# A change to a kernel

A Trainium2 kernel in raw Bass. Each change is traced through the code before it is run; then its result is given, and at the end why.

## The inputs

From the reference program:

~~~python
kernel_name = 'mk_metaformer_d4_conv_nhwc384_r4_c60a18'
~~~

The reference program's inputs, by name, type and shape:

~~~text
x: float32 [16, 16, 16, 96]
L0_conv_Wqkv: float32 [96, 288]
L0_conv_bqkv: float32 [288]
L0_conv_Wm: float32 [96, 96]
L0_conv_bm: float32 [96]
L0_conv_rel_table: float32 [49, 3]
L0_ffn_W1: float32 [384, 96]
L0_ffn_b1: float32 [384]
L0_ffn_W2: float32 [96, 384]
L0_ffn_b2: float32 [96]
L1_conv_w_qkv: float32 [96, 288]
L1_conv_w_out: float32 [96, 96]
L1_conv_b_out: float32 [96]
L1_ffn_gate_w: float32 [96, 4]
L1_ffn_gate_b: float32 [4]
L1_ffn_w1: float32 [4, 96, 384]
L1_ffn_b1: float32 [4, 384]
L1_ffn_w2: float32 [4, 384, 96]
L1_ffn_b2: float32 [4, 96]
L2_conv_w_pw1: float32 [96, 192]
L2_conv_star_scale: float32 [1]
L2_conv_star_bias: float32 [1]
L2_conv_w1: float32 [2, 8, 24, 24]
L2_conv_b1: float32 [2, 8, 24]
L2_conv_w2: float32 [2, 8, 24, 24]
L2_conv_b2: float32 [2, 8, 24]
L2_conv_w_pw2: float32 [192, 96]
L2_ffn_gate_w: float32 [96, 4]
L2_ffn_gate_b: float32 [4]
L2_ffn_w1: float32 [4, 96, 384]
L2_ffn_b1: float32 [4, 384]
L2_ffn_w2: float32 [4, 384, 96]
L2_ffn_b2: float32 [4, 96]
L3_conv_pwconv1_w: float32 [96, 192]
L3_conv_act1_scale: float32 [1]
L3_conv_act1_bias: float32 [1]
L3_conv_fc1_w: float32 [96, 24]
L3_conv_mlp_scale: float32 [1]
L3_conv_mlp_bias: float32 [1]
L3_conv_fc2_w: float32 [24, 768]
L3_conv_complex_weights: float32 [14, 8, 4, 2]
L3_conv_pwconv2_w: float32 [192, 96]
L3_ffn_gate_w: float32 [96, 4]
L3_ffn_gate_b: float32 [4]
L3_ffn_w1: float32 [4, 96, 384]
L3_ffn_b1: float32 [4, 384]
L3_ffn_w2: float32 [4, 384, 96]
L3_ffn_b2: float32 [4, 96]
~~~

## The kernel

This version passes the check below. Parts that the changes do not touch are left out, as marked.

~~~python
import numpy as np
import concourse.bass as bass
from concourse import mybir
from contextlib import ExitStack
F32 = mybir.dt.float32
F32R = mybir.dt.float32r
ALU = mybir.AluOpType
ACT = mybir.ActivationFunctionType
AX = mybir.AxisListType
P = 128
IMGS, HW, C = 16, 16, 96
TOK = IMGS * HW * HW
TILES = TOK // P
GT = 4
GROUPS = TILES // GT
# ... lines 16 to 18 left out
HID, EXP = 384, 4
CH = HID // P
CK = EXP * CH
# ... lines 22 to 36 left out
def program(nc, a, out):
    ctx = ExitStack()
    with ctx:
# ... lines 40 to 43 left out
        PS = ctx.enter_context(nc.psum_tensor("PS", [P, 8, 512], F32))
        def bank(i, n=512, rows=P):
# ... lines 46 to 49 left out
        X = sb("X", [P, TILES * C])
# ... lines 51 to 107 left out
        M2 = [sb(f"M2_{i}", [P, CK, C]) for i in range(3)]
        B1 = [sb(f"B1_{i}", [P, CK]) for i in range(3)]
# ... lines 110 to 117 left out
        H = [sb(f"H{i}", [P, CK, GTOK]) for i in range(2)]
# ... lines 119 to 151 left out
        HA = hflat[0][:, 4352:4352 + GT * MED].rearrange("p (t m) -> p t m", t=GT)
        OF = [hflat[1][:, o:o + 1024].rearrange("p (c i n) -> p c i n", c=2, i=2) for o in (2304, 3840)]
        PF3 = hflat[1][:, 3456:3456 + 384].rearrange("p (i n) -> p i n", i=2)
        OU = hflat[1][:, 2304:2304 + 1152].rearrange("p (c i r n) -> p c i r n", c=2, i=2, r=2)
        PA = [hflat[1][:, o:o + HEADS * GTOK].rearrange("p (h t) -> p h t", h=HEADS) for o in (3072, 4608)]
        kT = hflat[0][:, 4608:4608 + HEADS * GTOK].rearrange("p (h t) -> p h t", h=HEADS)
        Y1 = [hflat[1][:, o:o + CH * FT * P].rearrange("p (c n) -> p c n", c=CH) for o in (0, CH * FT * P)]
        FX = hflat[0][:, CH * FT * P:CH * FT * P + FT * C].rearrange("p (t c) -> p t c", t=FT)
        FT_BANKS = (slice(0, 2), slice(5, 7))
        YH = hflat[0][:, 0:CH * FT * P].rearrange("p (c n) -> p c n", c=CH)
        EH = hflat[0][0:49, 0:16 * P].rearrange("p (j n) -> p j n", j=16)
        cwx = sb("cwx", [112, 2 * NF])
        RB = sb("RB", [112, 3, 2 * HF])
        CW = Y2[0:NF].rearrange("p t c -> p (t c)")[:, 0:8 * HF]
        CWS = sb("CWS", [P, 8 * HF], F32R)
        fc1 = sb("fc1", [C, 24])
        fc2 = sb("fc2", [24, NF * MED])
        msb = sb("msb", [24, 2])
        pl = sb("pl", [C, 2, 2])
        hr = sb("hr", [24, 2])
        hq = sb("hq", [24, 2])
        hh = sb("hh", [24, 2])
        lmx = sb("lmx", [C, 2, 2])
        lg = sb("lg", [C, NF, 2, 2])
        le = sb("le", [C, NF, 2, 2])
        lsum = sb("lsum", [C, 2, 2])
        lrc = sb("lrc", [C, 2, 2])
        RTm = sb("RTm", [C, 2, 2, NF])
        RT = [sb(f"RT{i}", [P, 4, C], F32R) for i in range(2)]
        MA = hflat[1][0:C, 0:1024].rearrange("p (q r n) -> p q r n", q=4, r=2)
        MB = hflat[1][0:C, 1152:2176].rearrange("p (q r n) -> p q r n", q=4, r=2)
        xin, x_first, watt, wffn, wmoe, wfft = (sem(n) for n in ("xin", "x_first", "watt", "wffn", "wmoe", "wfft"))
        ms_p, ms_v, ones_v, split_v = (sem(n) for n in ("ms_p", "ms_v", "ones_v", "split_v"))
        bias_pe, bias_v = sem("bias_pe"), sem("bias_v")
        wt_pe, wt_v, wm_s = sem("wt_pe"), sem("wt_v"), sem("wm_s")
        st_v, ag_p, xn_p = (sem(n) for n in ("st_v", "ag_p", "xn_p"))
        tp_pe, hi_a, lo_v, xt_used = (sem(n) for n in ("tp_pe", "hi_a", "lo_v", "xt_used"))
        xu = [sem(f"x_updated{i}") for i in range(8)]
        q_pe, k_pe, q_a, k_a, v_a, s_pe, sc_r, sc_a, mx_v, sub_v, exp_a = (
            sem(n) for n in ("q_pe", "k_pe", "q_a", "k_a", "v_a", "s_pe", "sc_r", "sc_a", "mx_v", "sub_v", "exp_a"))
        ptp_pe, pt_a, pt_v, tr_v, pv_pe, sum_v, rcp_v, nrm_v, ot_a, wo_pe = (
            sem(n) for n in ("ptp_pe", "pt_a", "pt_v", "tr_v", "pv_pe", "sum_v", "rcp_v", "nrm_v", "ot_a", "wo_pe"))
        ft_pe, fh_a, fl_v, fu_pe, y1_a, ab_v, gm1_v, gm2_v, g1_pe, g2_pe = (
            sem(n) for n in ("ft_pe", "fh_a", "fl_v", "fu_pe", "y1_a", "ab_v", "gm1_v", "gm2_v", "g1_pe", "g2_pe"))
        qs1_v, qs2_v = sem("qs1_v"), sem("qs2_v")
        fst_v, fag_p, fxn_p = (sem(n) for n in ("fst_v", "fag_p", "fxn_p"))
        cl_v, ge_a, fd_pe, y2_v = (sem(n) for n in ("cl_v", "ge_a", "fd_pe", "y2_v"))
        up_pe, gelu_a, dn_pe, gate_v, gexp_p, comb_v = (
            sem(n) for n in ("up_pe", "gelu_a", "dn_pe", "gate_v", "gexp_p", "comb_v"))
        part_v, row_d = sem("part_v"), sem("row_d")
        low_d = [sem(f"low_d{i}") for i in range(2)]
        h_pe, r_a, sq_a, h_v, dft_pe, xf_a, m1_pe, o1_a, m2_pe, z_a = (
            sem(n) for n in ("h_pe", "r_a", "sq_a", "h_v", "dft_pe", "xf_a", "m1_pe", "o1_a", "m2_pe", "z_a"))
        c_v, zx_p, o_v, fold_v, pp_pe, ps_a, id_pe = (sem(n) for n in ("c_v", "zx_p", "o_v", "fold_v", "pp_pe", "ps_a", "id_pe"))
        cw_pe, cw_a, w_pe, prod_v, y_p, pool_v, f1_pe, rt_a, rt_v, f2_pe, rt_pe, rt_x, le_a = (
            sem(n) for n in ("cw_pe", "cw_a", "w_pe", "prod_v", "y_p", "pool_v", "f1_pe", "rt_a", "rt_v", "f2_pe",
                             "rt_pe", "rt_x", "le_a"))
        cw_v, rt_h, sq2_a = sem("cw_v"), sem("rt_h"), sem("sq2_a")
        dc_a = sem("dc_a")
# ... lines 211 to 217 stand in the diff
        DB, IB = (0, 4, 6, 5), (3, 2)
        WB, SB3, PBK, CWB = (0, 1, 0, 1), (6, 4), 5, (0, 1, 2, 6)
        HB, B1B, B2B = ((1, 2), (4, 5)), (5, 0, 6, 4), (0, 4, 1, 2)
        def xt(g, t):
            return X[:, ds(g * (GT * C) + t * C, C)]
        def xg(g):
            return X[:, ds(g * (GT * C), GT * C)]
        def walk(eng, body, first, lo, hi, last):
            for g in range(first, lo):
                body(g, g % 2)
            with eng.Fori(0, (hi + 1 - lo) // 2) as pair:
                body(2 * pair + lo, lo % 2)
                body(2 * pair + (lo + 1), 1 - lo % 2)
            for g in range(hi + 1, last + 1):
                body(g, g % 2)
        def has(g, n, least=0, most=GROUPS - 1):
            return not isinstance(g, int) or least <= g + n <= most
        def after(eng, s, value):
            if not (isinstance(value, int) and value <= 0):
                eng.wait_ge(s, value)
        def scores(ka):
            if ka == 0:
                return PS[:, 3:4, 0:GT * HEADS * 32].rearrange("p b (u t h j) -> p (b u) t h j", u=2, t=2, h=HEADS)
            return PS[:, 3:5, 0:2 * HEADS * 64].rearrange("p u (t h j) -> p u t h j", t=2, h=HEADS)
        def attention_walk(eng, body):
            walk(eng, body, -2, 1, 4, GROUPS)
        def moe_walk(eng, body):
            walk(eng, body, -1, 1, 4, GROUPS - 1)
        def mixer_walk(eng, body, last=GROUPS - 1):
            walk(eng, body, -1, 1, 4, last)
        PREPS = {0: 7, 2: 9, 3: 9, 4: 9, 5: 9, 6: 9, 7: 7}
        EPS = {0: EPS_C, 2: EPS_C, 3: EPS_T, 4: EPS_C, 5: EPS_T, 6: EPS_C, 7: EPS_T}
        def eps_of(phase, n):
            return EPS[phase + 1] if isinstance(n, int) and n >= GROUPS else EPS[phase]
        @block.sync
        def _(sp):
            with nc.allow_non_contiguous_dma(reason="small weights"):
                n = TILES // 4
                for i in range(4):
                    sp.dma_start(X[:, i * n * C:(i + 1) * n * C].rearrange("p (i c) -> p i c", c=C),
                                 a["x"][i * n * P:(i + 1) * n * P, :].rearrange("(i p) c -> p i c", p=P))\
                      .then_inc(xin if i else x_first, 16)
                sp.dma_start(w1raw[:], a["L0_ffn_W1"].rearrange("(c p) i -> p c i", p=P)).then_inc(wffn, 16)
                sp.dma_start(w2raw[:], a["L0_ffn_W2"]).then_inc(wffn, 16)
                sp.dma_start(b1c[:], a["L0_ffn_b1"].rearrange("(c p) -> p c", p=P)).then_inc(wffn, 16)
                sp.dma_start(b2bc[:], a["L0_ffn_b2"].partition_broadcast(P)).then_inc(wffn, 16)
                def expert_rows(i):
                    sp.wait_ge(split_v, (4, EW[0] + 2, EW[1] + 2)[i])
                    sp.dma_start(raw[0:C, :].rearrange("c (e h) -> c e h", e=EXP),
                                 a[f"L{i + 1}_ffn_w1"].rearrange("e c h -> c e h")).then_inc(wm_s, 16)
                def low_rows(i):
                    sp.wait_ge(split_v, EW[i] + 2)
                    for r in range(3):
                        j, k = (x for x in range(3) if x != r)
                        for x, m in ((j, M1h[i]), (k, M1l[i])):
                            o = m[C:P].rearrange("p (t r n) -> p t r n", r=3, n=P)[:, :, r, :]
                            w = M1h[i][x * 32:x * 32 + 32].rearrange("p (t r n) -> p t r n", r=3, n=P)[:, :, r, :]
                            sp.dma_start(o.bitcast(F32), w.bitcast(F32)).then_inc(row_d, 16)
                def stack(e, g):
                    p = g % 2
                    sp.wait_ge(lo_v, 8 * (2 + 2 * e) + g + 1)
# ... lines 279 to 346 left out
                for g in range(2, GROUPS):
                    stack(0, g)
                low_rows(2)
                for e in range(1, 3):
                    for g in range(GROUPS):
                        stack(e, g)
            for g in range(GROUPS):
                sp.wait_ge(xu[7], g + 1)
                sp.dma_start(out[g * GTOK:(g + 1) * GTOK, :].rearrange("(i p) c -> p i c", p=P),
                             X[:, g * GT * C:(g + 1) * GT * C].rearrange("p (i c) -> p i c", c=C)).then_inc(stored, 16)
            sp.wait_ge(stored, 16 * GROUPS)
        @block.gpsimd
        def _(pool):
# ... lines 360 to 363 left out
            def normalise(m, eps, n, have, part, x, xn, turned, done):
# ... lines 365 to 377 left out
                after(pool, turned, m)
# ... lines 379 to 385 left out
            def prep(phase, k, n):
                x = xg(n - GROUPS if isinstance(n, int) and n >= GROUPS else n)
                normalise(8 * k + n, eps_of(phase, n), GT, st_v, ag_p, x, XN[:], tp_pe, xn_p)
            def attention(phase, k):
                def body(g, p):
                    if has(g, 3, 2, PREPS[phase]):
                        prep(phase, k, g + 3)
                attention_walk(pool, body)
            def moe(phase, k, e):
                def body(g, p):
                    b, n = 8 * e + g, 3 * (8 * e + g)
                    if has(g, 3, 2, PREPS[phase]):
                        prep(phase, k, g + 3)
                    if has(g, 0):
                        pool.wait_ge(gate_v, NGV * b + NGV)
                        after(pool, xu[phase], g)
# ... lines 402 to 411 left out
                    if has(g, 0):
# ... lines 413 to 415 left out
                        pool.tensor_tensor(x, x, GB[:, :, 0, :], ALU.add).then_inc(xu[phase], 1)
                moe_walk(pool, body)
            def mixer2(g, p):
                if has(g, 3, 2, PREPS[4]):
# ... lines 420 to 426 left out
            def mixer3(g, p):
# ... lines 428 to 439 left out
                if has(g, 3, 2, PREPS[6]):
# ... lines 441 to 462 left out
            mixer_walk(pool, mixer2, GROUPS)
            moe(5, 4, 1)
            mixer_walk(pool, mixer3, GROUPS)
            moe(7, 6, 2)
        @block.scalar
        def _(act):
# ... lines 469 to 482 left out
            def prep_hi(m, p, ups=None):
                act.wait_ge(tp_pe, m + 1)
                if ups is None:
                    after(act, xt_used, m - 1)
                else:
                    act.wait_ge(up_pe, ups)
                act.activation(XH[p][0:C, :], TB, ACT.Copy).then_inc(hi_a, 1)
            def ffn_hi(q):
                act.wait_ge(ft_pe, q + 1)
                act.activation(FH[0:C, :].rearrange("p (u n) -> p u n", u=2), PS[0:C, FT_BANKS[min(q, 1)], 0:3 * P], ACT.Copy)\
                   .then_inc(fh_a, 1)
            def attention(phase, ka):
                bs = 32 if ka == 0 else 64
                def body(g, p):
                    n, m = 8 * ka + g, 8 * ka + g
                    if ka == 0 and isinstance(g, int) and g == GROUPS - 1:
                        ffn_hi(0)
                    if has(g, 0) and ka == 1:
                        after(act, pv_pe, n)
                        for h in range(HEADS):
                            act.wait_ge(ptp_pe, 3 * g + h + 1)
                            act.activation(PT[:, h, :], bank(h), ACT.Copy).then_inc(pt_a, 1)
                    if has(g, 1):
                        act.wait_ge(sub_v, n + 2)
                        act.activation(SC[:, 0:GT * HEADS * bs], SC[:, 0:GT * HEADS * bs], ACT.Exp).then_inc(exp_a, 1)
                    if has(g, 0):
                        act.wait_ge(pv_pe, n + 1)
                        after(act, wo_pe, n)
                        act.activation(OT[0:C, :], bank(5, 512, C), ACT.Copy).then_inc(ot_a, 1)
                    if has(g, 2):
                        act.wait_ge(q_pe, n + 3)
                        after(act, s_pe, n + 2)
                        act.activation(qT[0:C, :], bank(0, 512, C), ACT.Copy, scale=QSCALE).then_inc(q_a, 1)
                        act.wait_ge(k_pe, n + 3)
                        for h in range(HEADS):
                            rows = slice(h * DH, (h + 1) * DH)
                            ins = act.activation(kT[rows, h, :], PS[rows, 1, :], ACT.Copy)
                        ins.then_inc(k_a, 1)
                    if has(g, 1):
                        act.wait_ge(xt_used, m + 2)
                        act.activation(V[:].rearrange("p t c -> p (t c)"), bank(2, GT * C), ACT.Copy).then_inc(v_a, 1)
                    if has(g, 3, 2, PREPS[phase]):
                        prep_hi(m + 3, 1 - p)
                attention_walk(act, body)
            prep_hi(0, 0)
            prep_hi(1, 1)
            attention(0, 0)
            for q in range(-1, FG):
                if 0 <= q + 1 < FG:
                    for j in range(6):
                        c, u = j // 2, j % 2
                        act.wait_ge(fu_pe, 6 * (q + 1) + j + 1)
                        after(act, ge_a, 3 * q)
                        act.activation(Y1[(q + 1) % 2][:, c, u * 3 * P:(u + 1) * 3 * P], bank(j % 3, 3 * P), ACT.Identity,
                                       bias=b1c[:, c:c + 1]).then_inc(y1_a, 1)
                if q + 2 < FG:
                    ffn_hi(q + 2)
                if 0 <= q + 1 < FG:
                    for c in range(CH):
                        act.wait_ge(cl_v, 3 * (q + 1) + c + 1)
                        after(act, fd_pe, 2 * (q + 1))
                        act.activation(YH[:, c, :], Y1[(q + 1) % 2][:, c, :], ACT.Gelu, scale=qs[:, 0:1]).then_inc(ge_a, 1)
            prep_hi(8, 0)
            prep_hi(9, 1)
# ... lines 547 to 553 stand in the diff
                def body(g, p):
                    if has(g, 1):
                        gelus(8 * e + g + 1, 1 - p, 0, 3)
                    if has(g, 2, 2, PREPS[phase]):
                        prep_hi(8 * k + g + 2, p, CK * (8 * e + g + 1))
                    if has(g, 1):
                        gelus(8 * e + g + 1, 1 - p, 3, CK)
                moe_walk(act, body)
            def mix_relu(kc, k, g):
                s = 8 * kc + g + 1
                if kc == 0:
                    after(act, h_v, 2 * s)
                act.wait_ge(h_pe, s + 1)
                for i in range(2):
                    if i == 1:
                        act.wait_ge(xt_used, 8 * k + g + 2)
                    ts = slice(2 * i, 2 * i + 2)
                    act.activation(R[kc][:, ts, :], bank(HB[kc][i], 2 * WID[kc]).rearrange("p (t m) -> p t m", t=2), ACT.Relu)\
                       .then_inc(r_a, 1)
            def mix_star(g, i):
                ts = slice(2 * i, 2 * i + 2)
                act.wait_ge(r_a, 2 * (8 + g + 1) + i + 1)
                act.activation(R[1][:, ts, :], R[1][:, ts, :], ACT.Square).then_inc(sq_a, 1)
                act.wait_ge(sq_a, 4 * g + 4 + 2 * i + 1)
                after(act, h_v, 2 * (8 + g + 1))
                act.activation(HH[1][:, ts, :], R[1][:, ts, :], ACT.Identity, bias=SBc[1][:, 1:2], scale=SBc[1][:, 0:1])\
                   .then_inc(sq_a, 1)
            def mix_spectrum(g, p):
                for n, j in enumerate(BY_IMAGE):
                    c, i = j // 2, j % 2
                    act.wait_ge(dft_pe, 4 * g + 4 + n + 1)
                    after(act, zx_p, 2 * g)
                    act.activation(XP[1 - p][:, c, i, :, :], bank(DB[j], 2 * FR).rearrange("p (r n) -> p r n", r=2), ACT.Copy,
                                   scale=SBc[0][:, 0:1]).then_inc(dc_a, 1)
                dc = XP[1 - p][:, :, :, 0, 0]
                act.wait_ge(dc_a, 4 * g + 8)
                act.activation(dc, dc, ACT.Identity, bias=SBc[0][:, 2:3]).then_inc(xf_a, 4)
            def mix_image(g, p, i):
                act.wait_ge(dft_pe, 4 * (8 + g + 1) + 2 * i + 2)
                after(act, prod_v, 8 * g)
                act.activation(XF[1 - p][:, :, :, i, :], bank(SB3[i], 512, C).rearrange("p (c r f) -> p c r f", c=2, r=2), ACT.Copy)\
                   .then_inc(xf_a, 2)
            def mix_out(kc, g):
                s = 8 * kc + g
                act.wait_ge(pp_pe, 2 * s + 2)
                after(act, id_pe, s)
                act.activation(PF3, PS[:, PBK, 0:4 * C].rearrange("p (i n) -> p i n", i=2), ACT.Copy).then_inc(ps_a, 2)
            def mixer2(g, p):
                if has(g, 1):
                    mix_relu(0, 3, g)
                if has(g, 2, 2, PREPS[4]):
                    prep_hi(24 + g + 2, p)
                if has(g, 0):
                    for j in range(4):
                        act.wait_ge(m1_pe, 4 * g + j + 1)
                        after(act, m2_pe, 4 * g)
                        act.activation(O1[:, j, :], bank(B1B[j], 2 * FR), ACT.Relu, bias=BB[0][:, j:j + 1]).then_inc(o1_a, 1)
                if has(g, 1):
                    for i in range(2):
# ... lines 613 to 626 left out
            mixer_walk(act, mixer2, GROUPS)
# ... lines 628 to 651 left out
            def mixer3(g, p):
# ... lines 653 to 657 left out
                if has(g, 2, 2, PREPS[6]):
# ... lines 659 to 671 left out
            mixer_walk(act, mixer3, GROUPS)
            moe(7, 6, 2)
        @block.vector
        def _(dve):
# ... lines 676 to 678 left out
            def halves(hi, lo, src, count):
                dve.tensor_copy(hi, src).then_inc(split_v, 1)
                dve.wait_ge(split_v, count + 1)
                dve.tensor_tensor(lo, src, hi.bitcast(F32), ALU.subtract).then_inc(split_v, 1)
            def prep_stats(m, n, prev, this):
                if isinstance(n, int) and n >= GROUPS:
                    dve.wait_ge(this, n - GROUPS + 1)
                    n = n - GROUPS
                elif isinstance(prev, tuple):
# ... lines 688 to 694 left out
            def prep_lo(m, p, pool=None):
                dve.wait_ge(hi_a, m + 1)
                dve.tensor_tensor(XL[p][0:C, :], TB, XH[p][0:C, :].bitcast(F32), ALU.subtract).then_inc(lo_v, 1)
                if pool is not None:
                    after(dve, f1_pe, pool - 1)
                    dve.tensor_reduce(pl[:, p, :], TB.rearrange("p (i n) -> p i n", i=2), AX.X, ALU.add).then_inc(pool_v, 1)
# ... lines 701 to 716 left out
            def attention(phase, ka, prev):
# ... lines 718 to 722 left out
                upd = xu[phase]
                def body(g, p):
                    n, m = 8 * ka + g, 8 * ka + g
                    if has(g, 3, 2, PREPS[phase]):
                        prep_stats(m + 3, g + 3, prev, upd)
                    if has(g, 2, 2, PREPS[phase]):
# ... lines 729 to 774 left out
                    if ka == 0 and isinstance(g, int):
                        if g == 5:
                            dve.wait_ge(xn_p, 8)
                            dve.wait_ge(xu[0], 2)
# ... lines 779 to 783 left out
                        if g == GROUPS - 1:
                            for j in range(6):
                                first_max(0, j)
                    if ka == 1 and isinstance(g, int) and g == GROUPS:
# ... lines 788 to 853 left out
            def zero_rows(e, buffers):
                dve.wait_ge(dn_pe, 4 * GROUPS * (e + 1))
# ... lines 856 to 872 left out
            dve.wait_ge(xu[0], GROUPS)
# ... lines 874 to 883 left out
            for q in range(-1, FG + 1):
# ... lines 885 to 896 left out
                if r >= 0:
# ... lines 898 to 900 left out
                    dve.scalar_tensor_tensor(x6(r), Y2[:], qs[:, 1:2], x6(r), ALU.mult, ALU.add).then_inc(xu[1], 1)
# ... lines 902 to 920 left out
                if output:
                    after(dve, xu[1], q)
                    for u in range(2):
                        dve.wait_ge(fd_pe, 2 * q + u + 1)
                        dve.tensor_tensor(Y2[:, 3 * u:3 * u + 3, :], bank(3 + u, 3 * C).rearrange("p (t c) -> p t c", t=3),
                                          b2bc[:].unsqueeze(1).to_broadcast([P, 3, C]), ALU.add).then_inc(y2_v, 1)
                    dve.wait_ge(y2_v, 3 * q + 2)
                    dve.tensor_reduce(am1[:, 1:2], Y2[:], AX.XY, ALU.max, apply_absolute_value=True).then_inc(gm2_v, 1)
                if FG - 2 <= q < FG:
                    dve.wait_ge(fxn_p, FG)
                    prep_stats(8 + q - (FG - 2), q - (FG - 2), (xu[1], 2), None)
            for i in range(2):
                prep_lo(8 + i, i)
            attention(2, 1, (xu[1], FG))
            def gating_head(b, m, b_layer):
                dve.wait_ge(xt_used, m + 1)
                dve.tensor_tensor(gs[:], GP.rearrange("p (t e) -> p t e", t=GT),
                                  GBr[b_layer][:].unsqueeze(1).to_broadcast([P, GT, 2 * EXP]), ALU.add).then_inc(gate_v, 1)
                dve.wait_ge(gate_v, NGV * b + 1)
                sc = gs[:, :, 0:EXP]
                dve.tensor_tensor(sc, sc, gs[:, :, EXP:], ALU.add).then_inc(gate_v, 1)
                dve.wait_ge(gate_v, NGV * b + 2)
                dve.tensor_reduce(smx[:], sc, AX.X, ALU.max).then_inc(gate_v, 1)
                dve.wait_ge(gate_v, NGV * b + 3)
                dve.tensor_tensor(dl[:], sc, smx[:].unsqueeze(2).to_broadcast([P, GT, EXP]), ALU.subtract).then_inc(gate_v, 1)
            def gating_tail(b):
                exr = ex[:].unsqueeze(3).to_broadcast([P, GT, EXP, EXP])
                exc = ex[:].unsqueeze(2).to_broadcast([P, GT, EXP, EXP])
                dve.wait_ge(gexp_p, b + 1)
                dve.tensor_tensor(cg[:], exc, exr, ALU.is_gt)
                dve.tensor_tensor(ce[:], exc, exr, ALU.is_ge)
                dve.tensor_reduce(s0[:], ex[:], AX.X, ALU.add).then_inc(gate_v, 1)
                dve.wait_ge(gate_v, NGV * b + 5)
                dve.tensor_tensor(cg[:], cg[:], tie[:, 0, :, :].unsqueeze(1).to_broadcast([P, GT, EXP, EXP]), ALU.mult)
                dve.tensor_tensor(ce[:], ce[:], tie[:, 1, :, :].unsqueeze(1).to_broadcast([P, GT, EXP, EXP]), ALU.mult)\
                   .then_inc(gate_v, 1)
                dve.wait_ge(gate_v, NGV * b + 6)
                dve.tensor_tensor(cg[:], cg[:], ce[:], ALU.add).then_inc(gate_v, 1)
                dve.wait_ge(gate_v, NGV * b + 7)
                dve.tensor_reduce(rk[:], cg[:], AX.X, ALU.add).then_inc(gate_v, 1)
                dve.wait_ge(gate_v, NGV * b + 8)
                dve.scalar_tensor_tensor(me[:], rk[:], 2.0, ex[:], ALU.is_lt, ALU.mult).then_inc(gate_v, 1)
                dve.wait_ge(gate_v, NGV * b + 9)
                dve.tensor_reduce(s1[:], me[:], AX.X, ALU.add).then_inc(gate_v, 1)
                dve.wait_ge(gate_v, NGV * b + 10)
                dve.scalar_tensor_tensor(s1[:], s0[:], 1e-9, s1[:], ALU.mult, ALU.add).then_inc(gate_v, 1)
                dve.wait_ge(gate_v, NGV * b + 11)
                dve.reciprocal(s0[:], s1[:]).then_inc(gate_v, 1)
                dve.wait_ge(gate_v, NGV * b + 12)
                dve.tensor_tensor(G[:], me[:], s0[:].unsqueeze(2).to_broadcast([P, GT, EXP]), ALU.mult).then_inc(gate_v, 1)
                dve.wait_ge(gate_v, NGV * b + 13)
            def combine(b, g, t):
                dve.wait_ge(dn_pe, 4 * b + t + 1)
                for e in range(EXP):
                    if e > 0:
                        dve.wait_ge(part_v, 3 * (4 * b + t) + e)
                    ins = dve.scalar_tensor_tensor(xt(g, t), bank(4 + t % 2)[:, e * C:(e + 1) * C], G[:, t, e:e + 1],
                                                   xt(g, t), ALU.mult, ALU.add)
                    if e < EXP - 1:
                        ins.then_inc(part_v, 1)
                ins.then_inc(comb_v, 1)
            def moe(phase, k, e, pool_next=False):
                def body(g, p):
# ... lines 984 to 994 stand in the diff
                        for t in range(2, GT):
                            combine(b, g, t)
                    if has(g, 1):
                        gating_tail(b + 1)
                moe_walk(dve, body)
            moe(3, 2, 0)
            def mix_halves(kc, g, i):
                s = 8 * kc + g + 1
                after(dve, dft_pe, 4 * s)
                if kc == 0:
                    dve.wait_ge(sq2_a, 2 * g + 2 + i + 1)
                    x, o = R[0], HH[0]
                else:
                    dve.wait_ge(sq_a, 4 * g + 4 + 2 * i + 2)
                    x, o = HH[1], HA
                dve.tensor_tensor(o[:, 2 * i, :], x[:, 2 * i, :], x[:, 2 * i + 1, :], ALU.add)
                dve.tensor_tensor(o[:, 2 * i + 1, :], x[:, 2 * i, :], x[:, 2 * i + 1, :], ALU.subtract).then_inc(h_v, 1)
            def mix_x(kc, g, upd):
                dve.wait_ge(id_pe, 8 * kc + g + 1)
                dve.tensor_tensor(xg(g), xg(g), bank(IB[kc], GT * C), ALU.add).then_inc(upd, 1)
            def mixer2(g, p):
                m = 24 + g
                if has(g, 3, 2, PREPS[4]):
                    prep_stats(m + 3, g + 3, xu[3], xu[4])
                if has(g, -1):
                    after(dve, pp_pe, 2 * (g - 1))
                    for c in range(2):
                        dve.wait_ge(zx_p, 2 * (g - 1) + c + 1)
                        dve.wait_ge(c_v, 2 * (g - 1) + c + 1)
                        dve.tensor_tensor(OU[:, c].rearrange("p i r n -> p (i r n)"), ZX[:, c, :], CL[:, c, :], ALU.subtract)\
                           .then_inc(o_v, 1)
                    dve.wait_ge(o_v, 2 * g)
                    O = OU.rearrange("p c i r n -> p (c i) r n")
                    dve.tensor_tensor(O[:, :, 0, 0:16], O[:, :, 0, 0:16], O[:, :, 0, 2 * HF:], ALU.add)
                    dve.tensor_tensor(O[:, :, 1, 0:16], O[:, :, 1, 0:16], O[:, :, 1, 2 * HF:], ALU.subtract).then_inc(fold_v, 1)
                    dve.wait_ge(fold_v, 2 * g - 1)
                    dve.tensor_copy(O[:, :, 1, 0:2], O[:, :, 0, 2 * HF:2 * HF + 2]).then_inc(fold_v, 1)
                if has(g, 2, 2, PREPS[4]):
                    prep_lo(m + 2, p)
                if has(g, 1):
                    for i in range(2):
                        mix_halves(0, g, i)
                if has(g, 0):
                    for c in range(2):
                        dve.wait_ge(z_a, 4 * g + 2 * c + 2)
                        dve.tensor_scalar(CL[:, c, :], Z[:, c].rearrange("p i r n -> p (i r n)"), LAMBDA, -LAMBDA, ALU.min, ALU.max)\
                           .then_inc(c_v, 1)
                if has(g, -1):
                    mix_x(0, g - 1, xu[4])
                if isinstance(g, int) and g == 5:
                    expert_weights(2)
            mixer_walk(dve, mixer2, GROUPS)
            moe(5, 4, 1, pool_next=True)
            def routing_star(i):
                dve.wait_ge(rt_a, 2 * i + 2)
                dve.tensor_scalar(hh[:], hq[:], msb[:, 0:1], msb[:, 1:2], ALU.mult, ALU.add).then_inc(rt_v, 1)
            def routing_max(i):
                dve.wait_ge(f2_pe, i + 1)
# ... lines 1053 to 1080 left out
            def mixer3(g, p):
                m = 40 + g
                prep = has(g, 2, 2, PREPS[6])
# ... lines 1084 to 1095 left out
                if has(g, 3, 2, PREPS[6]):
                    prep_stats(m + 3, g + 3, xu[5], xu[6])
# ... lines 1098 to 1109 left out
                if has(g, -1):
                    mix_x(1, g - 1, xu[6])
# ... lines 1112 to 1116 left out
            mixer_walk(dve, mixer3, GROUPS)
            moe(7, 6, 2)
        @block.tensor
        def _(pe):
# ... lines 1121 to 1124 left out
            def prep_turn(m, windows=False, extra=None):
                pe.wait_ge(xn_p, m + 1)
                after(pe, lo_v, m)
                if extra:
                    after(pe, *extra)
                for t in range(GT):
                    o = TB[:, t * P:(t + 1) * P]
                    if windows:
                        o = o.rearrange("p (h r c) -> p r h c", h=2, r=8)
                    ins = pe.transpose(o, XN[:, t, :], ident[:])
                ins.then_inc(tp_pe, 1)
# ... lines 1136 to 1154 left out
            def attention(phase, ka):
                wh, wl = WAh[ka], WAl[ka]
                bs = 32 if ka == 0 else 64
                def body(g, p):
                    n, m = 8 * ka + g, 8 * ka + g
                    more = has(g, 1)
                    if ka == 0 and isinstance(g, int) and g == GROUPS - 1:
                        pe.wait_ge(q_a, GROUPS)
                        pe.wait_ge(k_a, GROUPS)
# ... lines 1164 to 1186 left out
                    if has(g, -1):
                        if not has(g, 0):
                            pe.wait_ge(xu[phase], g - 1)
# ... lines 1190 to 1207 left out
                    if has(g, 2):
                        xh, xl = XH[p], XL[p]
                        pe.wait_ge(lo_v, m + 3)
                        three(bank(0, 512, C), wh[:, 0:C], wl[:, 0:C], xh[:], xl[:]).then_inc(q_pe, 1)
                        three(bank(1, 512, C), wh[:, C:2 * C], wl[:, C:2 * C], xh[:], xl[:]).then_inc(k_pe, 1)
                    if ka == 0 and isinstance(g, int) and g == -2:
# ... lines 1214 to 1220 left out
                    if has(g, 3, 2, PREPS[phase]):
                        prep_turn(m + 3, ka == 1 and has(g, 3))
                    if ka == 0 and isinstance(g, int) and g == GROUPS - 1:
# ... lines 1224 to 1228 left out
            prep_turn(0)
            for j in range(16):
                ins = pe.matmul(PS[:, 0, j * HEADS:(j + 1) * HEADS], EH[:, j, :], rel[:], start=True, stop=True)
            ins.then_inc(bias_pe, 1)
            prep_turn(1)
            pe.wait_ge(wffn, 16 * 4)
            for c in range(CH):
                ins = pe.transpose(PS[0:C, 1, c * P:(c + 1) * P], w1raw[:, c, :], ident[:])
            ins.then_inc(wt_pe, 1)
            for c in range(CH):
                ins = pe.transpose(PS[:, 2, c * C:(c + 1) * C], w2raw[:, c * P:(c + 1) * P], ident[0:C, 0:C])
            ins.then_inc(wt_pe, 1)
            pe.wait_ge(split_v, 4)
            pe.wait_ge(bias_v, 2)
            pe.wait_ge(wt_v, 1)
            pe.wait_ge(ms_v, 3)
            pe.wait_ge(ones_v, 1)
            attention(0, 0)
            pe.wait_ge(xu[0], GROUPS)
            def down(lo, hi):
                for t in range(lo, hi):
                    for c in range(CH):
                        ins = pe.matmul(PS[:, 3 + t // 3, (t % 3) * C:(t % 3 + 1) * C], YH[:, c, t * P:(t + 1) * P],
                                        W2B[:, c, :], start=c == 0, stop=c == CH - 1)
                return ins
            def second_max(r):
                pe.wait_ge(gm2_v, 2 * r + 1)
                pe.wait_ge(qs1_v, 3 * min(r + 1, FG - 1) + 1)
                pe.transpose(PS[0:1, 7, 256:256 + P], am1[:, 1:2], ident[:]).then_inc(g2_pe, 1)
            def second_scale(r):
                pe.wait_ge(gm2_v, 2 * r + 2)
                pe.matmul(PS[:, 7, 384:385], onesf[0:1, :], gmx[:, 1:2], start=True, stop=True).then_inc(g2_pe, 1)
            for q in range(-1, FG + 1):
                r = q - 1
                for j in range(6):
                    if 0 < q + 1 < FG:
                        ffn_up(q + 1, j)
                    if r >= 0 and j == 2:
                        second_max(r)
                    if r >= 0 and j == 4:
                        second_scale(r)
                if q + 2 < FG:
                    ffn_turn(q + 2)
                if 0 <= q + 1 < FG:
                    pe.wait_ge(gm1_v, 2 * (q + 1) + 1)
                    after(pe, qs2_v, 3 * (q - 1) + 1)
                    pe.transpose(PS[0:1, 7, 0:P], am1[:, 0:1], ident[:]).then_inc(g1_pe, 1)
                if 0 <= q < FG:
                    pe.wait_ge(ge_a, 3 * q + 3)
                    after(pe, y2_v, 3 * q)
                    down(0, 2)
                if 0 <= q + 1 < FG:
                    pe.wait_ge(gm1_v, 2 * (q + 1) + 2)
                    pe.matmul(PS[:, 7, P:P + 1], onesf[0:1, :], gmx[:, 0:1], start=True, stop=True).then_inc(g1_pe, 1)
                if 0 <= q < FG:
                    down(2, 3).then_inc(fd_pe, 1)
                    down(3, 6).then_inc(fd_pe, 1)
            pe.wait_ge(qs2_v, 3 * (FG - 1) + 1)
            prep_turn(8, True)
# ... lines 1288 to 1300 stand in the diff
                        pe.matmul(bank(UB[c]), M1l[e][:, cs], XS[p][k], start=False, stop=False)
                    for c in range(lo, hi):
                        rows, cs = slice(c % 3 * 32, c % 3 * 32 + 32), slice(c * P, (c + 1) * P)
                        pe.matmul(bank(UB[c]), M1h[e][rows, cs], XL[p][rows, :], start=False, stop=True).then_inc(up_pe, 1)
                def gate(b, p):
                    after(pe, gate_v, NGV * b - NGV + 1)
                    for t in range(GT):
                        ts, o = slice(t * P, (t + 1) * P), 2 * t * EXP
                        pe.matmul(GP[:, o:o + 2 * EXP], XH[p][0:C, ts], GW[e][0:C], start=True, stop=False)
                        ins = pe.matmul(GP[:, o:o + EXP], XL[p][0:C, ts], GW[e][0:C, 0:EXP], start=False, stop=True)
                    ins.then_inc(xt_used, 1)
                def down(b, g, p, t):
                    Y = bank(4 + t % 2, EXP * C)
                    if t == 0:
                        if isinstance(g, int) and g == 0:
                            pe.wait_ge(xu[phase - 1], GROUPS)
                        pe.wait_ge(gelu_a, CK * b + CK)
                        pe.wait_ge(gate_v, NGV * b + 1)
                    after(pe, comb_v, 4 * b + t - 1)
                    for x in range(EXP):
                        for c in range(CH):
                            j = x * CH + c
                            for rows in (slice(0, P // 2), slice(P // 2, P)):
                                ins = pe.matmul(Y[rows, x * C:(x + 1) * C], H[p][:, j, t * P + rows.start:t * P + rows.stop],
                                                M2[e][:, j, :], start=c == 0, stop=c == CH - 1)
                    ins.then_inc(dn_pe, 1)
                def body(g, p):
                    b, m = 8 * e + g, 8 * k + g
# ... lines 1329 to 1348 stand in the diff
                        down(b, g, p, 2)
                        down(b, g, p, 3)
                pe.wait_ge(row_d, 96 * (e + 1))
                moe_walk(pe, body)
            pe.wait_ge(split_v, 8)
            moe(3, 2, 0, 4)
            def mix_h(kc, k, g, p):
                m = 8 * k + g
                pe.wait_ge(lo_v, m + 2)
                for t in range(GT):
                    ts = slice(t * P, (t + 1) * P)
                    ins = three(PS[:, HB[kc][t // 2], (t % 2) * WID[kc]:(t % 2 + 1) * WID[kc]], XH[1 - p][0:C, ts], XL[1 - p][0:C, ts],
                                PWh[kc][:], PWl[kc][:])
                    if t == 1:
                        ins.then_inc(h_pe, 1)
                ins.then_inc(xt_used, 1)
            def mix_dft(kc, g, images=BY_IMAGE):
                s = 8 * kc + g + 1
                for j in images:
                    c, i = j // 2, j % 2
                    pe.wait_ge(h_v, 2 * s + i + 1)
                    if kc == 0 and DB[j] in B2B:
                        after(pe, z_a, 4 * g + 1 + B2B.index(DB[j]))
                    if kc == 0:
                        o, x, f, w = bank(DB[j], 2 * FR), HH[0], FDFT, P
                    else:
                        o, x, f, w = PS[0:C, SB3[i], 4 * c * HF:4 * (c + 1) * HF], HA, FD3, C
                    o = o.rearrange("p (r e n) -> p e r n", r=2, e=2) if kc == 1 else \
                        o.rearrange("p (r u e n) -> p e r u n", r=2, u=9, e=2)
                    for odd in range(2):
                        ins = pe.matmul(o[:, odd], x[:, 2 * i + odd, c * w:(c + 1) * w], f[:, odd, :], start=True, stop=True)
                    ins.then_inc(dft_pe, 1)
            def mix_channels(kc, g, p):
                if kc == 1 and isinstance(g, int) and g == 0:
                    pe.wait_ge(pad_v, 1)
                for i in range(2):
                    if kc == 1:
                        pe.wait_ge(y_p, 4 * g + 2 * i + 2)
                    for n in range(2):
                        for c in range(2):
                            w = OF[p][:, c, i, n * P:(n + 1) * P] if kc == 1 else OU[:, c, i, n, 0:P]
                            ins = pe.matmul(PS[:, PBK, (2 * i + n) * C:(2 * i + n + 1) * C], w, PO[kc][:, c, :], start=c == 0, stop=c == 1)
                    ins.then_inc(pp_pe, 1)
            def mix_tokens(kc, g):
                s = 8 * kc + g
                pe.wait_ge(ps_a, 2 * s + 2)
                w = (GDFT, GD3)[kc]
                for kk in range(2):
                    o = bank(IB[kc], GT * C).rearrange("p (i k c) -> p k i c", i=2, k=2)[:, kk]
                    for n in range(2):
                        ins = pe.matmul(o, w[:, n * (1 + kk) if kc == 1 else 2 * n + kk, :], PF3[:, :, n * C:(n + 1) * C], start=n == 0, stop=n == 1)
                ins.then_inc(id_pe, 1)
            def first_mlp(g, p):
                for c in range(2):
                    for r in range(2):
                        for h in range(2):
                            rows = slice(64 * h, 64 * h + 64)
                            ins = pe.matmul(bank(B1B[2 * c + h], 2 * FR), BW1[rows, c, r, :], XP[p][rows, c, :, r, :],
                                            start=r == 0, stop=r == 1)
# ... lines 1408 to 1416 left out
            def mixer2(g, p):
# ... lines 1418 to 1420 left out
                if has(g, 2, 2, PREPS[4]):
                    prep_turn(24 + g + 2)
# ... lines 1423 to 1439 left out
            pe.wait_ge(xu[3], GROUPS)
            pe.wait_ge(split_v, 14)
            mixer_walk(pe, mixer2, GROUPS)
            pe.wait_ge(split_v, 18)
            moe(5, 4, 1, IB[0])
            pe.wait_ge(xu[5], GROUPS)
# ... lines 1446 to 1448 left out
            def route_in(i, p):
                pe.wait_ge(pool_v, i + 1)
# ... lines 1451 to 1470 left out
            def mixer3(g, p):
# ... lines 1472 to 1483 left out
                if has(g, 2, 2, PREPS[6]):
                    prep_turn(40 + g + 2, False, (rt_v, 5 * (g + 1 if has(g, 1) else GROUPS - 1) + 3))
# ... lines 1486 to 1494 left out
                if has(g, -1):
                    if not has(g, 0):
                        pe.wait_ge(xu[6], g - 1)
# ... lines 1498 to 1504 left out
            mixer_walk(pe, mixer3, GROUPS)
# ... lines 1506 to 1572 left out
    both = np.stack([inv2, inv2 * np.array([1, -1])[:, None, None]], 0)
# ... lines 1574 to 1587 left out
~~~

## The check

Each version is built for the chip and then run in the instruction-level simulator with its race detector on. The run must end, and the outputs must be finite and agree with the reference within bounds. A version can fail by a data race, a semaphore race, a deadlock, NaN or inf, wrong values, a read of memory that it has not written, or a refusal by the build. The simulator fills memory that was never written with NaN and refuses most reads of bytes that still belong to an earlier tile.

## Change 1, to the kernel above

~~~diff
--- before.py
+++ after.py
@@ -211,7 +211,8 @@
         stored, rt_m, gb_p, pad_v = (sem(n) for n in ("stored", "rt_m", "gb_p", "pad_v"))
         block = ctx.enter_context(nc.Block())
         EW, MW = (4, 14, 18), 8
-        UB = (0, 1, 2, 3, 6, 0, 1, 2, 3, 6, 0, 1)
+        UB = (0, 1, 2, 3, 6, 7, 0, 1, 2, 3, 6, 7)
+        GELUS = (5, 0, 1, 2, 3, 4, 6, 7, 8, 9, 10, 11)
         NGV = 13
         NWFFT = 6 + 2 + 4 + 5 + (16 + 4) + (8 + 8) + 5
         BY_IMAGE = (0, 2, 1, 3)
@@ -547,7 +548,7 @@
             attention(2, 1)
             def moe(phase, k, e):
                 def gelus(b, p, lo, hi):
-                    for c in range(lo, hi):
+                    for c in GELUS[lo:hi]:
                         act.wait_ge(up_pe, CK * b + c + 1)
                         after(act, dn_pe, 4 * b - 4)
                         act.activation(H[p][:, c, :], bank(UB[c]), ACT.Gelu, bias=B1[e][:, c:c + 1]).then_inc(gelu_a, 1)
@@ -984,11 +985,12 @@
                     b, m = 8 * e + g, 8 * k + g
                     if has(g, 3, 2, PREPS[phase]):
                         prep_stats(m + 3, g + 3, xu[phase - 1], xu[phase])
+                    if has(g, 0):
+                        combine(b, g, 0)
                     if has(g, 2, 2, PREPS[phase]):
                         prep_lo(m + 2, p, g + 2 - GROUPS if pool_next and isinstance(g, int) and g + 2 >= GROUPS else None)
                     if has(g, 0):
-                        for t in range(2):
-                            combine(b, g, t)
+                        combine(b, g, 1)
                     if has(g, 1):
                         gating_head(b + 1, m + 1, e)
                     if has(g, 0):
@@ -1288,13 +1290,18 @@
             prep_turn(9, True)
             attention(2, 1)
             def moe(phase, k, e, busy):
-                def up(b, p, lo, hi):
+                def up(b, p, lo, hi, turned=None):
                     for c in range(lo, hi):
-                        if isinstance(b, int) and b == 8 * e and c == busy:
-                            pe.wait_ge(xu[phase - 1], GROUPS)
-                        last = max((x for x in range(CK) if x < c and UB[x] == UB[c]),
-                                   default=max(x for x in range(CK) if UB[x] == UB[c]) - CK)
-                        after(pe, gelu_a, CK * b + last + 1)
+                        if isinstance(b, int) and b == 8 * e:
+                            if c == busy:
+                                pe.wait_ge(xu[phase - 1], GROUPS)
+                            if c == 5:
+                                pe.wait_ge(lo_v, 8 * k + 2)
+                        if c == 11 and turned is not None:
+                            pe.wait_ge(lo_v, turned)
+                            if phase == 5 and isinstance(b, int) and b - 8 * e + 1 >= GROUPS:
+                                pe.wait_ge(pool_v, b - 8 * e + 2 - GROUPS)
+                        after(pe, gelu_a, CK * b + (GELUS.index(c - 6) + 1 if c >= 6 else GELUS.index(c + 6) + 1 - CK))
                         j, k = (x for x in range(3) if x != c % 3)
                         cs = slice(c * P, (c + 1) * P)
                         pe.matmul(bank(UB[c]), M1h[e][:, cs], XS[p][j], start=True, stop=False)
@@ -1329,20 +1336,18 @@
                     if has(g, 1):
                         pe.wait_ge(lo_v, m + 2)
                         pe.wait_ge(low_d[1 - p], 40 * (b + 1 - (1 - p)) + 80)
-                        up(b + 1, 1 - p, 0, 3)
-                    if has(g, 2, 2, PREPS[phase]):
-                        prep_turn(m + 2)
-                    if has(g, 1):
-                        up(b + 1, 1 - p, 3, 6)
+                        up(b + 1, 1 - p, 0, 6)
                     if has(g, 0):
                         down(b, g, p, 0)
+                    if has(g, 2, 2, PREPS[phase]):
+                        prep_turn(m + 2, extra=(gelu_a, CK * (b + 1) + (1 if has(g, 1) else 0)))
+                    if has(g, 0):
                         down(b, g, p, 1)
                     if has(g, 1):
-                        up(b + 1, 1 - p, 6, 9)
                         if has(g, 0):
                             pe.wait_ge(comb_v, 4 * b + 1)
                         gate(b + 1, 1 - p)
-                        up(b + 1, 1 - p, 9, CK)
+                        up(b + 1, 1 - p, 6, CK, m + 3 if has(g, 2, 2, PREPS[phase]) else None)
                     if has(g, 0):
                         if has(g, 1):
                             pe.wait_ge(gate_v, NGV * (b + 1) + 1)
~~~

### Trace

1. Hunks in order.
 - `UB` becomes (0,1,2,3,6,7) twice. Bank 7 is new to `up`. `GELUS` is a new order with 5 first.
 - ACT `gelus` walks `GELUS[lo:hi]`.
 - DVE `moe`: `combine(b, g, 0)` moves ahead of `prep_lo`; `combine(b, g, 1)` stays after it.
 - PE `up`: new waits on `lo_v` at c=5, and on `lo_v` and `pool_v` at c=11; the `gelu_a` formula is rewritten.
 - PE `body`: `up` 0–5, `down` 0, `prep_turn` with an extra `gelu_a` wait, `down` 1, `gate`, `up` 6–11.

2. The new bank. The line defining `TB` is left out. It is [C, 512] fp32, 2048 bytes, a full bank. The old `up` used 0–3 and 6, and `down` uses 4 and 5, so `TB` can only be bank 7. `GP` fits only in the spare columns of bank 4 or 5; the wait `comb_v, 4 * b + 1` before `gate` fits bank 4. Bank 7 therefore alternates between `up` c=5, `prep_turn` and `up` c=11.

3. Gelu counts. ACT increments `gelu_a` in the order 5,0,1,2,3,4,6..11.
 - c=6 follows c=0 on bank 0: index 1, so it waits for 12b+2, which is gelu 0 done.
 - c=11 follows c=5: 12b+1, gelu 5 done.
 - c=0 follows c=6 of the block before: 12b+7-12 = 12b-5, the seventh gelu of block b-1, which is c=6.
 - c=5 follows c=11 of the block before: 12b.
 - At b=0 the values for c=0 and c=5 are zero or negative and `after` skips them.
 - ACT waits `up_pe` at 12b+6 before gelu 5, so c=0..5 are all written.
 All counts match.

4. Middle trip, say g=2, e=0, k=2, m=18, b=2.
 - PE waits `lo_v` 20, so prep 19 has been read from `TB` by DVE, and by ACT before that, since `prep_lo` waits `hi_a`.
 - `up(3, ..)` c=5 writes bank 7 after gelu 11 of block 2.
 - `prep_turn(20)` waits `gelu_a` 37, gelu 5 of block 3, so ACT is off bank 7.
 - c=11 waits `lo_v` 21: ACT and DVE have read prep 20.
 - The next trip's c=5 waits `gelu_a` 48.
 Each handover of bank 7 has its wait.

5. First trip, and the name `k` inside `up`. The line `j, k = (x for x in range(3) if x != c % 3)` makes `k` local to `up`, so `pe.wait_ge(lo_v, 8 * k + 2)` does not read the layer's k. At c=5 the last assignment was at c=4: c%3=1, giving j=0, k=2. The wait is always `lo_v` 18. It is bound, so nothing raises. For phase 3 (k=2) 18 is the intended number. For phase 5 the intended value would be 34, for phase 7 it would be 50. Does c=5 then overwrite `TB` while prep 33 is still being read?

6. Phase 5. `body(-1)` waits `lo_v` 33, covering prep 32 only. However busy is `IB[0]` = 3, so at c=3 PE waits `xu[4]` 8. The eighth increment is `mix_x(0, 7, ..)` in DVE's `mixer2` at g=8. `prep_lo` for prep 33 stands in `mixer2` at g=7, earlier on DVE. The Trainium skill states that VectorE's queue is strict FIFO, and the increment comes with a later instruction on that queue; prep 33's ACT read was waited for through `hi_a`. So c=3 closes bank 7 before c=5.

7. Phase 7. PE's call of `moe` is left out, so its busy value is not printed. `mix_x(1, ..)` reads bank `IB[1]` = 2, and c=2 is the `up` that writes bank 2 first; the pattern of phase 5 puts busy at 2. A wait for `xu[6]` 8 then covers prep 49's `prep_lo` by the same DVE order: g=7 before `mix_x(1, 7, ..)` at g=8. No printed line shows an escape, though this case rests on an unseen argument.

8. The pool reduction. In phase 5 `prep_lo` also reduces `TB` for preps 40 and 41 after incrementing `lo_v`, so `lo_v` alone would not cover it. At g=6 `up` gets b=8e+7; b-8e+1 = 8, so c=11 waits `pool_v` 1, the reduction of prep 40. At g=7 there is no `up`, and `prep_turn(41)` follows that c=11 on PE and also waits `gelu_a` 12·16 = 192, all of the phase. It cannot overwrite a bank still being read.

9. Tail without preps. In phase 7 `PREPS` is 7, so the last turn is at g=5. At g=6 `turned` is None, but PE has waited `lo_v` m+2, which is 8k+8, prep 7. Bank 7 is free for c=5 and c=11.

10. Deadlock around the moved turn. At trip g:
 - PE `up` 0–5 needs gelus of the block before, issued by ACT in trip g-1.
 - `down` 0 needs `gate_v` 13b+1 and `comb_v` 4b-1, both from DVE's trip g-1.
 - `prep_turn` needs gelu 5, which ACT issues before its own `prep_hi`, and `xn_p` m+3 from the pool's trip g-1.
 - `prep_hi` needs that turn and `up_pe` of block b, already met.
 - DVE `combine` 0 needs only `down` 0, then `prep_lo` needs `prep_hi`.
 - `gate` needs `comb_v` 4b+1, incremented by `combine` 0, now before `prep_lo`.
 - c=8 needs gelu 2, after `prep_hi`; c=11 needs `prep_lo`.
 - `gating_head` needs `gate`, and `combine` 1 needs `down` 1, issued before `gate`.
 The pool's prep m+3 needs `prep_turn(m+2)`, which needs nothing of the pool from this trip. No cycle appears.

11. Buffers under the reorder. `prep_hi` overwrites `XH[p]` after `up_pe` 12(b+1); `gate(b)` precedes `up` 6–11 of block b on PE, and matmuls complete in program order, as the Trainium skill states. `gate(b+1)` writes bank 4 after `combine` 0 and beside `combine` 1 on bank 5, and `down` 2 still waits for `gating_head`'s read. `H[1-p]` is guarded by `dn_pe` 4b. `combine` 0 uses `G` from the previous trip's `gating_tail`.

12. Weighing. The mis-scoped `k` is a real slip, but the `xu` wait at an earlier c covers what it misses. The riskiest new access is the first `up` c=5 on bank 7 in phases 5 and 7, closed by `pe.wait_ge(xu[phase - 1], GROUPS)` at c=busy. The remaining doubt is phase 7's unseen busy value. The forecast is a pass.

Verdict before the run: it passes the check (chance of passing: 85 in 100).

### Result

The version passed the check.

## Why change 1 passed

A near version failed with a data race:

~~~text
PsumBankConflict: PSUM bank conflict (core 0): PE WRITE(PS) and the earlier DVE READ(PS) both use PSUM bank 7, partitions 0-31, and nothing orders them: the earlier instruction is DVE instruction #1162 and engine PE is only synchronized with DVE instructions through #1161.
Prior Instruction I-6713 : DVE TensorReduce out=[dt.float32@pl_set:[[4, 96], [1, 2]]] in=[dt.float32@PS_set+3584:[[4096, 96], [256, 2], [1, 256]]] op=AluOpType.add axis=AxisListType.X  update:S[pool_v]++1
[cut]
~~~

From that version to this one:

~~~diff
--- before.py
+++ after.py
@@ -1300,4 +1300,6 @@
                         if c == 11 and turned is not None:
                             pe.wait_ge(lo_v, turned)
+                            if phase == 5 and isinstance(b, int) and b - 8 * e + 1 >= GROUPS:
+                                pe.wait_ge(pool_v, b - 8 * e + 2 - GROUPS)
                         after(pe, gelu_a, CK * b + (GELUS.index(c - 6) + 1 if c >= 6 else GELUS.index(c + 6) + 1 - CK))
                         j, k = (x for x in range(3) if x != c % 3)
~~~

The easiest place to break is bank 7, which `UB` now gives to `up` for c=5 and c=11 while `prep_turn` still puts `TB` there. In phase 5, at g=6 and g=7, `prep_lo` reads `TB` twice: the `tensor_tensor` that increments `lo_v`, then the `tensor_reduce` that increments `pool_v`. So `pe.wait_ge(lo_v, turned)` covers only the first read. At g=6, `up` receives b=8e+7, so b-8e+1 = 8 and `pe.wait_ge(pool_v, b - 8 * e + 2 - GROUPS)` waits for 1, the reduction of prep 40.

The near version differs only by those two lines. Its message names a PE write against `DVE TensorReduce` with `update:S[pool_v]++1`, input at `PS_set+3584`, which is 7 × 512. The output has no offset in `pl`, which fits p=0, hence g=6. PE was ordered only through DVE #1161, likely the subtraction, and the reduction is #1162. The PE matmul is not named; c=11 is likely.

The rule is the message's, and the PSUM page agrees: two engines in one bank and quadrant need an order between them. At g=7 no `up` runs. The first c=5 of phase 5 is ordered by `pe.wait_ge(xu[phase - 1], GROUPS)` at c=3.

On a chip. No chip run of this version is shown, and a pass in the simulator leaves that open.

The trace in hindsight. The forecast was right. Step 8 decided it: it named the second read of `TB` and the wait that covers it, as the near message confirms. Recounted: 12b+2, 12b-5, 12b and 12b+1 in step 3; 20, 37, 21 and 48 in step 4; `lo_v` 18 from the local k in step 5; `pool_v` 1 and 192 in step 8. The message settles step 2's inference that `TB` is bank 7. The pass settles, for the checker, that phase 7's first c=5 is ordered, though not the busy value that step 7 guessed, and the deadlock argument of step 10. Step 2's place for `GP`, and step 7's order in `mixer3`, rested on left-out lines.

To carry over. When a PSUM bank gains a second writer, list every read of the old tile after the counter being waited on. A reader that increments that counter and then reads the bank again needs a wait that covers the later read too.
